# Spreading the layer-0 attention denominators in nodes0: alternating row groups of the PE array, a second copy of the inverses, and four PSUM banks

A Trainium2 kernel in raw Bass, reviewed for correctness before it was run.

## The reference

~~~python
import numpy as np
import jax
import jax.numpy as jnp
def _softmax(x, axis=-1):
    return jax.nn.softmax(x, axis=axis)
def _gelu(x):
    return jax.nn.gelu(x, approximate=True)
def _silu(x):
    return jax.nn.silu(x)
def _sigmoid(x):
    return jax.nn.sigmoid(x)
def _layernorm(x, axis=-1, eps=1e-05):
    m = jnp.mean(x, axis=axis, keepdims=True)
    v = jnp.var(x, axis=axis, keepdims=True)
    return (x - m) / jnp.sqrt(v + eps)
def _scatter_add(tgt, idx, src, axis=0):
    return tgt.at[idx].add(src)
def _segment_sum(src, seg, n):
    return jax.ops.segment_sum(src, seg, n)
kernel_name = 'mk_gnn_resnorm_d2_gnn_r8_0d7f06'
def setup_inputs(seed: int=0):
    np.random.seed(seed)
    _w = jnp.asarray
    def _rec_inputs():
        import jax
        import jax.numpy as jnp
        _gk = jax.random.key(seed)
        x = -0.000202 + 1 * jax.random.normal(jax.random.fold_in(_gk, 1), (12500, 128), jnp.float32)
        _s = jax.random.randint(jax.random.fold_in(_gk, 2), (100000,), 0, 12500, jnp.int32)
        _d = jax.random.randint(jax.random.fold_in(_gk, 3), (100000,), 0, 12500, jnp.int32)
        _loop = jnp.arange(12500, dtype=jnp.int32)
        src = jnp.concatenate([_s, _d, _loop])
        dst = jnp.concatenate([_d, _s, _loop])
        _o = jnp.argsort(dst, stable=True)
        src = src[_o]
        dst = dst[_o]
        edge_attr_128 = -4.21973e-05 + 0.999841 * jax.random.normal(jax.random.fold_in(_gk, 11), (212500, 128), jnp.float32)
        return (x, src, dst, edge_attr_128)
    x, src, dst, edge_attr_128 = _rec_inputs()
    def _L0_gnn_setup():
        import jax, jax.numpy as jnp
        import numpy as np
        NUM_HEADS = 8
        BN_EPS = 1e-05
        ATTN_EPS = 1e-06
        key = jax.random.key(seed)
        N, E, D = (6250, 75000, 128)
        ks = jax.random.split(key, 7)
        s = 1.0 / np.sqrt(D).astype(np.float32)
        return {'x': jax.random.normal(ks[0], (N, D), jnp.float32), 'edge_attr': jax.random.normal(ks[1], (E, D), jnp.float32), 'WQ': jax.random.normal(ks[2], (D, D), jnp.float32) * s, 'WK': jax.random.normal(ks[3], (D, D), jnp.float32) * s, 'WV': jax.random.normal(ks[4], (D, D), jnp.float32) * s, 'WE': jax.random.normal(ks[5], (D, D), jnp.float32) * s, 'bn_gamma': jnp.ones((D,), jnp.float32), 'bn_beta': jnp.zeros((D,), jnp.float32), 'edge_index': jax.random.randint(ks[6], (2, E), 0, N, dtype=jnp.int32)}
    _L0_gnn_all = _L0_gnn_setup()
    _L0_gnn_in = {k: v for k, v in _L0_gnn_all.items() if k in ('WQ', 'WK', 'WV', 'WE', 'bn_gamma', 'bn_beta')}
    del _L0_gnn_all
    def _L1_gnn_setup():
        import jax, jax.numpy as jnp
        import numpy as np
        NEG_SLOPE = 0.2
        BN_EPS = 1e-05
        SM_EPS = 1e-16
        def _bn_relu(h, gamma, beta):
            mu = h.mean(axis=0)
            var = ((h - mu) ** 2).mean(axis=0)
            return jax.nn.relu((h - mu) * jax.lax.rsqrt(var + BN_EPS) * gamma + beta)
        N, E, C = (6250, 100000, 128)
        key = jax.random.key(seed)
        ks = jax.random.split(key, 12)
        s = 1.0 / np.sqrt(C)
        return {'x': jax.random.normal(ks[0], (N, C), jnp.float32), 'edge_index': jax.random.randint(ks[1], (2, E), 0, N, jnp.int64), 'W': jax.random.uniform(ks[2], (C, C), jnp.float32, -s, s), 'att_src': jax.random.uniform(ks[3], (C,), jnp.float32, -s, s), 'att_dst': jax.random.uniform(ks[4], (C,), jnp.float32, -s, s), 'bias_gat': jnp.zeros((C,), jnp.float32), 'W1': jax.random.uniform(ks[5], (C, C), jnp.float32, -s, s), 'b1': jax.random.uniform(ks[6], (C,), jnp.float32, -s, s), 'g1': jnp.ones((C,), jnp.float32), 'be1': jnp.zeros((C,), jnp.float32), 'W2': jax.random.uniform(ks[7], (C, C), jnp.float32, -s, s), 'b2': jax.random.uniform(ks[8], (C,), jnp.float32, -s, s), 'g2': jnp.ones((C,), jnp.float32), 'be2': jnp.zeros((C,), jnp.float32)}
    _L1_gnn_all = _L1_gnn_setup()
    _L1_gnn_in = {k: v for k, v in _L1_gnn_all.items() if k in ('W', 'att_src', 'att_dst', 'bias_gat', 'W1', 'b1', 'g1', 'be1', 'W2', 'b2', 'g2', 'be2')}
    del _L1_gnn_all
    return {'x': x, 'src': src, 'dst': dst, 'edge_attr_128': edge_attr_128, 'L0_gnn_WQ': _L0_gnn_in['WQ'], 'L0_gnn_WK': _L0_gnn_in['WK'], 'L0_gnn_WV': _L0_gnn_in['WV'], 'L0_gnn_WE': _L0_gnn_in['WE'], 'L0_gnn_bn_gamma': _L0_gnn_in['bn_gamma'], 'L0_gnn_bn_beta': _L0_gnn_in['bn_beta'], 'L1_gnn_W': _L1_gnn_in['W'], 'L1_gnn_att_src': _L1_gnn_in['att_src'], 'L1_gnn_att_dst': _L1_gnn_in['att_dst'], 'L1_gnn_bias_gat': _L1_gnn_in['bias_gat'], 'L1_gnn_W1': _L1_gnn_in['W1'], 'L1_gnn_b1': _L1_gnn_in['b1'], 'L1_gnn_g1': _L1_gnn_in['g1'], 'L1_gnn_be1': _L1_gnn_in['be1'], 'L1_gnn_W2': _L1_gnn_in['W2'], 'L1_gnn_b2': _L1_gnn_in['b2'], 'L1_gnn_g2': _L1_gnn_in['g2'], 'L1_gnn_be2': _L1_gnn_in['be2']}
def reference(x, src, dst, edge_attr_128, L0_gnn_WQ, L0_gnn_WK, L0_gnn_WV, L0_gnn_WE, L0_gnn_bn_gamma, L0_gnn_bn_beta, L1_gnn_W, L1_gnn_att_src, L1_gnn_att_dst, L1_gnn_bias_gat, L1_gnn_W1, L1_gnn_b1, L1_gnn_g1, L1_gnn_be1, L1_gnn_W2, L1_gnn_b2, L1_gnn_g2, L1_gnn_be2):
    import jax
    import jax.numpy as jnp
    def _L0_gnn_ref(x, edge_attr, WQ, WK, WV, WE, bn_gamma, bn_beta, edge_index):
        import jax, jax.numpy as jnp
        import numpy as np
        NUM_HEADS = 8
        BN_EPS = 1e-05
        ATTN_EPS = 1e-06
        N, D = x.shape
        H = NUM_HEADS
        dh = D // H
        Q = (x @ WQ).reshape(N, H, dh)
        K = (x @ WK).reshape(N, H, dh)
        V = (x @ WV).reshape(N, H, dh)
        Eh = (edge_attr @ WE).reshape(-1, H, dh)
        src, dst = (edge_index[0], edge_index[1])
        score = K[src] * Q[dst] / jnp.sqrt(jnp.float32(dh)) * Eh
        score = jnp.exp(jnp.clip(score.sum(-1, keepdims=True), -5.0, 5.0))
        msg = V[src] * score
        wV = jax.ops.segment_sum(msg, dst, num_segments=N)
        Z = jax.ops.segment_sum(score, dst, num_segments=N)
        h_attn = (wV / (Z + ATTN_EPS)).reshape(N, D)
        h = x + h_attn
        mean = h.mean(axis=0)
        var = jnp.mean((h - mean) ** 2, axis=0)
        return (h - mean) * jax.lax.rsqrt(var + BN_EPS) * bn_gamma + bn_beta
    def _L1_gnn_ref(x, edge_index, W, att_src, att_dst, bias_gat, W1, b1, g1, be1, W2, b2, g2, be2):
        import jax, jax.numpy as jnp
        import numpy as np
        NEG_SLOPE = 0.2
        BN_EPS = 1e-05
        SM_EPS = 1e-16
        def _bn_relu(h, gamma, beta):
            mu = h.mean(axis=0)
            var = ((h - mu) ** 2).mean(axis=0)
            return jax.nn.relu((h - mu) * jax.lax.rsqrt(var + BN_EPS) * gamma + beta)
        N = x.shape[0]
        loops = jnp.arange(N, dtype=edge_index.dtype)
        src = jnp.concatenate([edge_index[0], loops])
        dst = jnp.concatenate([edge_index[1], loops])
        xl = x @ W
        a_src = xl @ att_src
        a_dst = xl @ att_dst
        e = jax.nn.leaky_relu(a_src[src] + a_dst[dst], NEG_SLOPE)
        m = jax.ops.segment_max(e, dst, num_segments=N)
        e = jnp.exp(e - m[dst])
        denom = jax.ops.segment_sum(e, dst, num_segments=N)
        alpha = e / (denom[dst] + SM_EPS)
        out = jax.ops.segment_sum(alpha[:, None] * xl[src], dst, num_segments=N) + bias_gat
        h = _bn_relu(out @ W1 + b1, g1, be1)
        h = _bn_relu(h @ W2 + b2, g2, be2)
        return h + x
    edge_index = jnp.stack([src, dst])
    x = _layernorm(x + _L0_gnn_ref(x, edge_attr_128, L0_gnn_WQ, L0_gnn_WK, L0_gnn_WV, L0_gnn_WE, L0_gnn_bn_gamma, L0_gnn_bn_beta, edge_index), axis=-1)
    x = _layernorm(x + _L1_gnn_ref(x, edge_index, L1_gnn_W, L1_gnn_att_src, L1_gnn_att_dst, L1_gnn_bias_gat, L1_gnn_W1, L1_gnn_b1, L1_gnn_g1, L1_gnn_be1, L1_gnn_W2, L1_gnn_b2, L1_gnn_g2, L1_gnn_be2), axis=-1)
    return x
_drawn_inputs = setup_inputs
def setup_inputs(seed=0):
    import zlib
    import numpy as np
    out = dict(_drawn_inputs(seed))
    spreads = {'L0_gnn_bn_gamma': (1.0, 0.2),
     'L0_gnn_bn_beta': (0.0, 0.1),
     'L1_gnn_bias_gat': (0.0, 0.8),
     'L1_gnn_g1': (1.0, 0.2),
     'L1_gnn_be1': (0.0, 0.279),
     'L1_gnn_g2': (1.0, 0.2),
     'L1_gnn_be2': (0.0, 0.1)}
    factors = {'L1_gnn_b1': 8.0, 'L1_gnn_b2': 8.0}
    for name, (base, spread) in spreads.items():
        noise = np.random.default_rng([zlib.crc32(name.encode()), seed]).standard_normal(out[name].shape)
        drawn = base * np.exp(spread * noise) if base else spread * noise
        out[name] = jnp.asarray(drawn.astype(out[name].dtype))
    for name, factor in factors.items():
        out[name] = (out[name] * factor).astype(out[name].dtype)
    return out
~~~

## The kernel before

This version passed the check below.

Parts that the change does not touch are left out, as marked.

~~~python
from contextlib import ExitStack
import concourse.bass as bass
from concourse import mybir
F32 = mybir.dt.float32
I32 = mybir.dt.int32
ALU = mybir.AluOpType
ACT = mybir.ActivationFunctionType
AX = mybir.AxisListType.X
P = 128
D = 128
H = 8
DH = D // H
N = 12500
E = 212500
G = 512
NG = -(-N // G)
NP = NG * G
T = G // P
NB = NP // P
CE = 512
K = CE // P
U, V = 8, 16
B = 8
STAGES = 4
NC = -(-(-(-E // CE)) // V) * V
CR = 104
CJ = NC // CR
W = 64
SG = N // NG
ROW1 = 132
LAST = E - (NC - 1) * CE
FAR_ROW = 32
SHIFTS = N // W + 1
FAR = 1.0e6
MASKED = -1.0e30
NORM_EPS = 1e-5
PIECES = ((0, 3), (3, 12), (12, NG))
DEN_PIECES = ((0, 2), (2, 9), (9, 17), (17, NG))
XK_PIECES = ((0, 2), (2, 6), (6, 11), (11, 18), (18, NG))
CLEAR_PIECES = ((0, 8), (8, 15), (15, 20), (20, NG))
LEAD = 2
DMA_LEAD = 16
ATTN_EPS = 1e-6
SM_EPS = 1e-16
ROW0 = 2 * D + H
SLOPE = 0.2
CLIP = 5.0
# ... lines 48 to 62 left out
def counted(nc, ctx, m, name):
    m["used"].append(ctx.enter_context(nc.semaphore(name)))
# ... lines 65 to 118 left out
def build(nc, xt, xk, src_cols, dst_rows, dst_cols, edges, weights, vectors, out):
    with ExitStack() as ctx:
        def sb(name, shape, dt=F32):
            return ctx.enter_context(nc.sbuf_tensor(name, shape, dt))
        def dram(name, shape, dt=F32):
            return nc.dram_tensor(name, shape, dt, kind="Internal").ap()
# ... lines 125 to 140 left out
        m["vec"] = sb("vec", [P, 11])
        m["ident"] = sb("ident", [P, P])
        m["iota"] = sb("iota", [P, W])
        m["shifts"] = sb("shifts", [P, SHIFTS])
        m["used"] = []
        m["passed"] = ctx.enter_context(nc.semaphore("passed"))
        m["rows_in"] = [ctx.enter_context(nc.semaphore(f"rows_in{i}")) for i in range(V)]
# ... lines 148 to 162 left out
def edges0(nc, m, xt, xk, src_cols, dst_rows, dst_cols, edges, weights, vectors):
    with ExitStack() as ctx:
        sem = lambda name: counted(nc, ctx, m, name)
        sb = lambda name, shape, dt=F32: ctx.enter_context(nc.sbuf_tensor(name, shape, dt))
        ps = lambda name, shape: ctx.enter_context(nc.psum_tensor(name, shape, F32))
        acc = m["acc"]
        kv_weights_in, weights_in, rows_in, cols_in = sem("kv_weights_in"), sem("weights_in"), sem("rows_in"), sem("cols_in")
        xk_in = [sem(f"xk_in{piece}") for piece in range(len(XK_PIECES))]
        base_ready, base_stored, base_back = sem("base_ready"), sem("base_stored"), sem("base_back")
        ident_zero, made, step, scratch_free = sem("ident_zero"), sem("made"), sem("pro_step"), sem("scratch_free")
# ... lines 173 to 225 left out
        def _(sp):
# ... lines 227 to 256 left out
            sp.wait_ge(base_stored, 32)
            sp.dma_start(m["base_row"][0:1, 0:NC], m["base_table"].unsqueeze(0)).then_inc(base_back, 16)
            sp.dma_start(m["base_row"][FAR_ROW:FAR_ROW + 1, 0:NC], m["far_table"].unsqueeze(0)).then_inc(base_back, 16)
            sp.dma_start(base_all_i[:], m["base_table"].partition_broadcast(P)).then_inc(base_back, 16)
            for g in range(9, NG - 4):
# ... lines 262 to 285 left out
        def _(pool):
            nc.gpsimd.memset(m["ident"][:], 0.0).then_inc(ident_zero, 1)
            pool.wait_ge(ident_zero, 1)
            nc.gpsimd.affine_select(out=m["ident"][:], in_=m["ident"][:], compare_op=ALU.not_equal, fill=1.0,
                                    base=0, pattern=[[-1, P]], channel_multiplier=1).then_inc(made, 1)
            nc.gpsimd.iota(m["iota"][:], pattern=[[1, W]], base=0, channel_multiplier=0,
# ... lines 292 to 321 left out
        def _(pe):
# ... lines 323 to 325 left out
            for g in range(NG):
                for piece, (first, end) in enumerate(XK_PIECES):
                    if g == first:
                        pe.wait_ge(xk_in[piece], 16)
# ... lines 330 to 393 left out
        def _(act):
            act.dma_start(m["w"][:, WK:WV + 1], weights[:, WK:WV + 1]).then_inc(kv_weights_in, 16)
            for piece, (first, end) in enumerate(XK_PIECES):
                act.dma_start(acc[:, 1, first * G:end * G], xk[:, first * G:end * G]).then_inc(xk_in[piece], 16)
                if piece == 1:
                    act.dma_start(m["w"][:, WQ], weights[:, WQ]).then_inc(weights_in, 16)
# ... lines 400 to 433 left out
        def _(dve):
# ... lines 435 to 444 left out
            dve.wait_ge(base_ready, 1)
            nc.vector.tensor_tensor(low, rows, base_f[0:CR, :].unsqueeze(2).to_broadcast([CR, CJ, CE]),
                                    ALU.subtract).then_inc(local_ready, 1)
            dve.wait_ge(weights_in, 48)
            nc.vector.tensor_scalar(m["w"][:, WQ], m["w"][:, WQ], DH ** -0.5, None, ALU.mult).then_inc(q_scaled, 1)
            dve.wait_ge(cols_in, 16)
            do(nc.vector.tensor_copy(m["dst_local"][:], cols_i))
# ... lines 452 to 454 left out
            do(nc.vector.tensor_tensor(m["dst_local"][:], m["dst_local"][:],
                                       base_all[:].unsqueeze(2).to_broadcast([P, NC, K]), ALU.subtract))
            reach = far_row[FAR_ROW:FAR_ROW + 1]
            do(nc.vector.tensor_copy(reach[:, 0:NC], m["base_row"][FAR_ROW:FAR_ROW + 1, 0:NC]))
# ... lines 459 to 463 left out
            nc.vector.tensor_tensor(line[:], line[:], fold[:], ALU.subtract).then_inc(line_split, 1)
            nc.vector.tensor_tensor(halves[:], m["ident"][:, 0:W], m["ident"][:, W:P], ALU.add).then_inc(halves_made, 1)
            lead(dve, [gated, added], LEAD)
            def one_hot(c, u):
# ... lines 468 to 474 left out
            def attend(c, u):
# ... lines 476 to 485 left out
                dve.wait_ge(gated, c + 1 + LEAD)
                nc.vector.tensor_reduce(score[:, b], prod[:].rearrange("p (h d) -> p h d", d=DH), AX,
                                        ALU.add).then_inc(mult, 1)
                dve.wait_ge(mult, c * 2 + 2)
                nc.vector.tensor_scalar(score[:, b], score[:, b], CLIP, -CLIP, ALU.min, ALU.max).then_inc(scored, 1)
            def value(c, u):
                dve.wait_ge(weighed, c + 1)
                values = kv[:, u, :, D:2 * D].rearrange("p k (h d) -> p k h d", d=DH)
                nc.vector.tensor_tensor(values, values, ps_weights.unsqueeze(3).to_broadcast([P, K, H, DH]),
                                        ALU.mult).then_inc(valued, 1)
            bases = base_registers(dve, regs, U, "dve0_base")
# ... lines 497 to 507 left out
            one_hot_turned(1, 1)
            for first, end in CLEAR_PIECES:
                dve.wait_ge(projected, 2 * end)
                nc.vector.memset(acc[:, 1, first * G:end * G], ATTN_EPS).then_inc(clear, 1)
            attend(0, 0)
            one_hot_turned(2, 2)
            value(0, 0)
            dve.wait_ge(clear, 1 + len(CLEAR_PIECES))
            def body(c, u, peeled):
                if u == 0:
# ... lines 518 to 527 left out
def far_windows0(nc, m, xt, src_cols, edges):
    with ExitStack() as ctx:
        sem = lambda name: counted(nc, ctx, m, name)
        sb = lambda name, shape, dt=F32: ctx.enter_context(nc.sbuf_tensor(name, shape, dt))
        ps = lambda name, shape: ctx.enter_context(nc.psum_tensor(name, shape, F32))
# ... lines 533 to 569 left out
        def _(pe):
            def body(c, j, visit):
# ... lines 572 to 574 left out
                for k in range(K):
                    nc.tensor.transpose(ps_hott[0:W, at(k, P)], hot[:, k], m["ident"][:])
                nc.tensor.matmul(ps_own[0:W, 0:D], xw[:], m["w"][:, WQ], start=True, stop=True).then_inc(turned, 1)
                pe.wait_ge(copied, visit)
# ... lines 579 to 602 left out
        def _(dve):
            dve.sem_inc(step, 4)
            def body(c, j, visit):
                do = Steps(dve, step, visit * 4).ordered
                do(nc.vector.tensor_tensor(nodes[:], m["iota"][:], m["shifts"][:, bass.ds(j, 1)].to_broadcast([P, W]),
                                           ALU.add))
                nc.vector.tensor_tensor(hot[:], m["dst_local"][:, bass.ds(c, 1), :].rearrange("p a k -> p (a k)")
                                        .unsqueeze(2).to_broadcast([P, K, W]),
                                        nodes[:].unsqueeze(1).to_broadcast([P, K, W]),
                                        ALU.is_equal).then_inc(hot_ready, 1)
                dve.wait_ge(spread, visit)
                dve.wait_ge(kv_in, visit * (16 * K))
                do(nc.vector.tensor_tensor(prod[:], ps_q[:], kv[:, :, 0:D], ALU.mult))
                do(nc.vector.tensor_tensor(prod[:], prod[:], ps_eh[:], ALU.mult))
                do(nc.vector.tensor_reduce(score[:], prod[:].rearrange("p k (h d) -> p (k h) d", d=DH), AX, ALU.add))
                nc.vector.tensor_scalar(score[:], score[:], CLIP, -CLIP, ALU.min, ALU.max).then_inc(scored, 1)
                dve.wait_ge(weighed, visit)
                values = kv[:, :, D:2 * D].rearrange("p k (h d) -> p k h d", d=DH)
                nc.vector.tensor_tensor(values, values, pex[:].unsqueeze(3).to_broadcast([P, K, H, DH]),
                                        ALU.mult).then_inc(valued, 1)
                base = window_base(nc, dve, m, c, j)
                window, weights = m["acc"][:, 0, bass.ds(base, W)], m["acc"][0:H, 1, bass.ds(base, W)]
                dve.wait_ge(summed, visit)
                nc.vector.tensor_tensor(weights, weights, ps_sum[0:H, W:2 * W], ALU.add).then_inc(added, 1)
                nc.vector.tensor_tensor(window, window, ps_sum[:, 0:W], ALU.add).then_inc(added, 1)
                dve.wait_ge(added, visit * 2)
            over_far_windows(dve, m, body)
def batch_norm_scale(nc, do, mv, rstd, scale, shift, gamma, beta):
    do(nc.vector.tensor_tensor(scale, rstd, gamma, ALU.mult))
    do(nc.vector.tensor_tensor(shift, mv[:, 0:1], scale, ALU.mult))
    return nc.vector.tensor_tensor(shift, beta, shift, ALU.subtract)
def moments(nc, do, hold, y, stats, mv):
    for k in range(T):
        last = nc.vector.bn_stats(stats[:, k], y[:, k])
    do(last)
    hold()
    for k in range(T):
        last = nc.vector.bn_aggr(mv[:, k], stats[:, k])
    do(last)
    return nc.vector.tensor_scalar(mv[:, :, 1], mv[:, :, 1], NORM_EPS, None, ALU.add)
def one_over_deviation(nc, out, var, power):
    return nc.gpsimd.tensor_tensor(out, var, power, ALU.pow)
def nodes0(nc, m, xt):
    with ExitStack() as ctx:
        done_with, m["used"] = m["used"], []
        sem = lambda name: counted(nc, ctx, m, name)
        sb = lambda name, shape, dt=F32: ctx.enter_context(nc.sbuf_tensor(name, shape, dt))
        ps = lambda name, shape: ctx.enter_context(nc.psum_tensor(name, shape, F32))
        xt_in = [sem(f"xt_in{piece}") for piece in range(len(PIECES))]
        prepared, wt_turned, wt_copied, wa_made, wa_ready = (sem("prepared"), sem("wt_turned"), sem("wt_copied"),
                                                             sem("wa_made"), sem("wa_ready"))
        den_out = [sem(f"den_out{piece}") for piece in range(len(DEN_PIECES))]
        inv_back = [sem(f"inv_back{piece}") for piece in range(len(DEN_PIECES))]
        inverted, inv_spread, heads_made = sem("inverted"), sem("inv_spread"), sem("heads_made")
        divided, h_ready, counted_slices = sem("h_divided"), sem("h_ready"), sem("counted_slices")
        h_step, bn_var, bn_dev = sem("h_step"), sem("bn_var"), sem("bn_dev")
        scale_ready, shift_ready, ct_made, ct_ready = sem("scale_ready"), sem("shift_ready"), sem("ct_made"), sem("ct_ready")
        y_ready, centred, sq_ready, yc_ready = sem("y_ready"), sem("y_centred"), sem("sq_ready"), sem("yc_ready")
        var_made, ln_var, ln_dev = sem("var_made"), sem("ln_var"), sem("ln_dev")
        rows_made, scaled, aside = sem("rows_made"), sem("rows_scaled"), sem("logits_aside")
        row_out = [sem(f"row_out{s}") for s in range(4)]
        acc, third, vec, w = m["acc"], m["third"], m["vec"], m["w"]
        rate, both = m["rate"], m["both"]
        inv = sb("inv", [P, NP * H // P])
        heads = sb("heads", [H, D])
        stats = sb("bn_slices", [P, NG, 6])
        mv, scale, shift = sb("bn_mv", [P, 2]), sb("bn_scale", [P, 1]), sb("bn_shift", [P, 1])
        dev, ct = sb("bn_dev", [P, 1]), sb("centred_shift", [P, 1])
        w1gt = sb("w1gt", [P, D])
        waug = sb("waug", [P, ROW1])
        centre_w = sb("centre_w", [P, P])
        over_d = sb("over_d", [P, 1])
        y = sb("y", [P, 4, G])
        sq = sb("sq", [P, 2, G])
        lvar = sb("lvar", [P, 2, T])
        xl = sb("xl", [P, 4, T, ROW1])
        ps_rows = ps("ps_rows", [P, 4, 512])
        ps_wide = ps("ps_wide", [P, 2, G])
        ps_small = ps("ps_small", [P, 2, 512])
        ps_xl = ps_rows.rearrange("p b (k d) -> p (b k) d", d=2 * D)
        table = m["xl_table"].rearrange("(g k p) d -> g p k d", k=T, p=P)
        den_part = [acc[0:H, 1, first * G:end * G].rearrange("h (a n) -> h a n", a=DH) for first, end in DEN_PIECES]
        inv_part = [inv[:, first * G // DH:end * G // DH] for first, end in DEN_PIECES]
        block = ctx.enter_context(nc.Block())
        @block.sync
        def _(sp):
            for piece in range(len(DEN_PIECES)):
                sp.dma_start(inv_part[piece], den_part[piece]).then_inc(den_out[piece], 16)
            for piece, (first, end) in enumerate(PIECES):
                sp.wait_ge(inv_back[piece], 16)
                sp.dma_start(third[:, first * G:end * G], xt[:, first * G:end * G]).then_inc(xt_in[piece], 16)
            for finished in done_with:
                sp.sem_clear(finished)
            for g in range(NG):
                sp.wait_ge(scaled, g + 1)
                sp.dma_start(table[g], xl[:, g % 4]).then_inc(row_out[g % 4], 16)
            for s in range(4):
                sp.wait_ge(row_out[s], 16 * ((NG + 3 - s) // 4))
        @block.gpsimd
        def _(pool):
            for piece, (first, end) in enumerate(PIECES):
                pool.wait_ge(xt_in[piece], 16)
                for g in range(first, end):
                    pool.wait_ge(divided, g + 1)
                    nc.gpsimd.tensor_tensor(acc[:, 0, at(g, G)], acc[:, 0, at(g, G)], third[:, at(g, G)],
                                            ALU.add).then_inc(h_ready, 1)
            pool.wait_ge(bn_var, 1)
            one_over_deviation(nc, dev[:], mv[:, 1:2], m["power"][:, 0:1]).then_inc(bn_dev, 1)
            def put_aside(g):
                pool.wait_ge(scaled, g + 1)
                nc.gpsimd.tensor_copy(both[:, at(g, T)], xl[:, g % 4, :, D:D + 2]).then_inc(aside, 1)
            for g in range(NG):
                pool.wait_ge(ln_var, g + 1)
                one_over_deviation(nc, rate[:, at(g, T)], lvar[:, g % 2], m["power"][:]).then_inc(ln_dev, 1)
                if g >= 2:
                    put_aside(g - 2)
            put_aside(NG - 2)
            put_aside(NG - 1)
            pool.wait_ge(aside, NG)
        @block.tensor
        def _(pe):
            nc.tensor.matmul(ps_wide[:, 0, 0:D], w[:, W1G], m["ident"][:], start=True, stop=True).then_inc(wt_turned, 1)
            def spread_inv(g):
                if g >= 2:
                    pe.wait_ge(divided, g - 1)
                nc.tensor.matmul(ps_wide[:, g % 2], heads[:], acc[0:H, 1, at(g, G)], start=True, stop=True).then_inc(inv_spread, 1)
            pe.wait_ge(wt_copied, 1)
            nc.tensor.matmul(ps_small[:, 1, 0:2], w1gt[:], vec[:, ASRC:ADST + 1], start=True, stop=True).then_inc(wa_made, 1)
            pe.wait_ge(heads_made, 1)
            for piece, (first, end) in enumerate(DEN_PIECES):
                pe.wait_ge(inv_back[piece], 16)
                for g in range(first, end):
                    spread_inv(g)
            pe.wait_ge(shift_ready, 1)
            pe.wait_ge(wa_ready, 1)
            def centre(g):
                pe.wait_ge(y_ready, g + 1)
                if g >= 2:
                    pe.wait_ge(yc_ready, g - 1)
                nc.tensor.matmul(ps_wide[:, g % 2], centre_w[:], y[:, g % 4], start=True, stop=True).then_inc(centred, 1)
            def variance(g):
                pe.wait_ge(sq_ready, g + 1)
                if g >= 2:
                    pe.wait_ge(ln_var, g - 1)
                for k in range(T):
                    mm = nc.tensor.matmul(ps_small[:, g % 2, k:k + 1], sq[:, g % 2, at(k, P)], over_d[:], start=True, stop=True)
                mm.then_inc(var_made, 1)
            def multiply(g):
                pe.wait_ge(yc_ready, g + 1)
                if g >= 2:
                    pe.wait_ge(scaled, g - 1)
                for k in range(T):
                    mm = nc.tensor.matmul(ps_xl[:, g % 2 * T + k, 0:ROW1], third[:, at(g * T + k, P)], waug[:],
                                          start=True, stop=True)
                mm.then_inc(rows_made, 1)
            centre(0)
            nc.tensor.matmul(ps_small[:, 0, 0:1], centre_w[:], shift[:], start=True, stop=True).then_inc(ct_made, 1)
            centre(1)
            pe.wait_ge(ct_ready, 1)
            variance(0)
            for g in range(NG):
                multiply(g)
                if exists(g + 2):
                    centre(g + 2)
                if exists(g + 1):
                    variance(g + 1)
        @block.scalar
        def _(act):
            act.wait_ge(wt_turned, 1)
            nc.scalar.copy(w1gt[:], ps_wide[:, 0, 0:D]).then_inc(wt_copied, 1)
            for piece in range(len(DEN_PIECES)):
                act.wait_ge(inverted, piece + 1)
                act.dma_start(den_part[piece], inv_part[piece]).then_inc(inv_back[piece], 16)
            act.wait_ge(ct_ready, 1)
            for g in range(NG):
                act.wait_ge(centred, g + 1)
                if g >= 2:
                    act.wait_ge(var_made, g - 1)
                nc.scalar.activation(sq[:, g % 2], ps_wide[:, g % 2], ACT.Square, bias=ct[:]).then_inc(sq_ready, 1)
                nc.scalar.activation(third[:, at(g, G)], ps_wide[:, g % 2], ACT.Identity, bias=ct[:]).then_inc(yc_ready, 1)
        @block.vector
        def _(dve):
            do = Steps(dve, h_step).ordered
            nc.vector.tensor_copy(heads[:].rearrange("p (b d) -> p b d", d=DH),
                                  m["ident"][0:H, 0:H].unsqueeze(2).to_broadcast([H, H, DH])).then_inc(heads_made, 1)
            nc.vector.memset(over_d[:], 1.0 / D).then_inc(prepared, 1)
            nc.vector.tensor_scalar(centre_w[:], m["ident"][:], 1.0 / D, None, ALU.subtract).then_inc(prepared, 1)
            do(nc.vector.memset(waug[:], 0.0))
            do(nc.vector.tensor_copy(waug[:, 0:D], w[:, W1G]))
            def invert(piece):
                dve.wait_ge(den_out[piece], 16)
                nc.vector.reciprocal(inv_part[piece], inv_part[piece]).then_inc(inverted, 1)
            def divide(g):
                part = acc[:, 0, at(g, G)]
                dve.wait_ge(inv_spread, g + 1)
                nc.vector.tensor_tensor(part, part, ps_wide[:, g % 2], ALU.mult).then_inc(divided, 1)
            def slice_stats(g):
                dve.wait_ge(h_ready, g + 1)
                nc.vector.bn_stats(stats[:, g], acc[:, 0, at(g, SG)]).then_inc(counted_slices, 1)
            for piece in range(3):
                invert(piece)
            dve.wait_ge(wa_made, 1)
            nc.vector.tensor_copy(waug[:, D:D + 2], ps_small[:, 1, 0:2]).then_inc(wa_ready, 1)
            for g in range(NG):
                if g == 4:
                    invert(3)
                divide(g)
                if g >= 2:
                    slice_stats(g - 2)
            slice_stats(NG - 2)
            slice_stats(NG - 1)
            dve.wait_ge(counted_slices, NG)
            do(nc.vector.bn_aggr(mv[:], stats[:].rearrange("p g s -> p (g s)")))
            nc.vector.tensor_scalar(mv[:, 1:2], mv[:, 1:2], NORM_EPS, None, ALU.add).then_inc(bn_var, 1)
            dve.wait_ge(bn_dev, 1)
            nc.vector.tensor_tensor(scale[:], dev[:], vec[:, GAMMA0:GAMMA0 + 1], ALU.mult).then_inc(scale_ready, 1)
            dve.wait_ge(scale_ready, 1)
            def add_x(g):
                if g >= 4:
                    dve.wait_ge(centred, g - 3)
                nc.vector.scalar_tensor_tensor(y[:, g % 4], acc[:, 0, at(g, G)], scale[:], third[:, at(g, G)], ALU.mult,
                                               ALU.add).then_inc(y_ready, 1)
            def add_eps(g):
                dve.wait_ge(var_made, g + 1)
                if g >= 2:
                    dve.wait_ge(ln_dev, g - 1)
                nc.vector.tensor_scalar(lvar[:, g % 2], ps_small[:, g % 2, 0:T], NORM_EPS, None, ALU.add).then_inc(ln_var, 1)
            def scale_rows(g):
                dve.wait_ge(ln_dev, g + 1)
                dve.wait_ge(rows_made, g + 1)
                if g >= 4:
                    dve.wait_ge(row_out[g % 4], 16 * (g // 4))
                    dve.wait_ge(aside, g - 3)
                nc.vector.tensor_tensor(xl[:, g % 4], ps_xl[:, at(g % 2, T), 0:ROW1],
                                        rate[:, at(g, T)].unsqueeze(2).to_broadcast([P, T, ROW1]), ALU.mult).then_inc(scaled, 1)
            do(nc.vector.tensor_tensor(shift[:], mv[:, 0:1], scale[:], ALU.mult))
            nc.vector.tensor_tensor(shift[:], vec[:, BETA0:BETA0 + 1], shift[:], ALU.subtract).then_inc(shift_ready, 1)
            add_x(0)
            dve.wait_ge(ct_made, 1)
            nc.vector.tensor_copy(ct[:], ps_small[:, 0, 0:1]).then_inc(ct_ready, 1)
            add_x(1)
# ... lines 844 to 851 left out
def edges1(nc, m, src_cols):
    with ExitStack() as ctx:
        sem = lambda name: ctx.enter_context(nc.semaphore(name))
        sb = lambda name, shape, dt=F32: ctx.enter_context(nc.sbuf_tensor(name, shape, dt))
        ps = lambda name, shape: ctx.enter_context(nc.psum_tensor(name, shape, F32))
# ... lines 857 to 943 left out
        def _(pe):
            lead(pe, [summed], LEAD)
            nc.tensor.matmul(ps_tops[0:NB, 0, 0:P], both[:, :, 1], m["ident"][:], start=True, stop=True).then_inc(ad_turned, 1)
            def spread_rate(g):
                if g >= 2:
                    pe.wait_ge(x1_ready, g - 1)
                for k in range(T):
                    mm = nc.tensor.matmul(ps_lg[:, g % 2, at(k, P)], rate[:, g * T + k:g * T + k + 1].to_broadcast([P, P]),
                                          m["ident"][:], start=True, stop=True)
                mm.then_inc(rate_spread, 1)
            def spread_self(g):
# ... lines 955 to 957 left out
                for k in range(T):
                    mm = nc.tensor.matmul(ps_lg[:, 2 + g % 2, at(k, P)],
                                          self_logit[:, g * T + k:g * T + k + 1].to_broadcast([P, P]),
                                          m["ident"][:], start=True, stop=True)
                mm.then_inc(self_spread, 1)
            def turn_row(g):
# ... lines 964 to 976 left out
            def turn_top(c, u):
                pe.wait_ge(largest, c + 1)
                nc.tensor.matmul(ps_top[0:W, u % 2, 0:P], top[:, u % 2], m["ident"][:], start=True, stop=True).then_inc(turned, 1)
            def spread_max(c, u):
                pe.wait_ge(column, c + 1)
                mm = nc.tensor.matmul(ps_max[:, u % 2, 0:W], col[:, u % 2:u % 2 + 1].to_broadcast([W, P]),
                                      m["ident"][0:W, 0:W], start=True, stop=True)
                if isinstance(c, int) and c == NC - 1:
                    mm.then_inc(turned, 1)
# ... lines 986 to 1049 left out
        def _(dve):
# ... lines 1051 to 1073 left out
            def find_off(c, u):
# ... lines 1075 to 1077 left out
                nc.vector.tensor_tensor(off[:], m["dst_local"][:, bass.ds(c, 1), :].rearrange("p a k -> p (a k)")
                                        .unsqueeze(2).to_broadcast([P, K, W]),
                                        ps_iota.unsqueeze(1).to_broadcast([P, K, W]),
                                        ALU.not_equal).then_inc(off_ready, 1)
            def mask(c, u):
# ... lines 1083 to 1103 left out
            def shift(c, u, running):
                b = u % 2
                dve.wait_ge(max_step, c + 1)
                nc.vector.tensor_tensor(drop[:, b], running, newm[:, b], ALU.subtract)
                nc.vector.tensor_tensor(lg[:, u % 4], lg[:, u % 4], newm[:, b].unsqueeze(1).to_broadcast([P, K, W]),
                                        ALU.subtract).then_inc(shifted, 1)
            def sum_slots(c, u):
# ... lines 1111 to 1113 left out
            def rescale(c, u, j):
                window = acc[:, 0:2, bass.ds(known_base(nc, dve, bases[j]), W)]
                dve.wait_ge(weighed, c + 1 + LEAD)
                nc.vector.tensor_tensor(window, window, fade[:, u % 4].unsqueeze(1).to_broadcast([P, 2, W]),
                                        ALU.mult).then_inc(rescaled, 1)
                return window
# ... lines 1120 to 1158 left out
def far_windows1(nc, m, src_cols):
    with ExitStack() as ctx:
        sem = lambda name: ctx.enter_context(nc.semaphore(name))
        sb = lambda name, shape, dt=F32: ctx.enter_context(nc.sbuf_tensor(name, shape, dt))
        ps = lambda name, shape: ctx.enter_context(nc.psum_tensor(name, shape, F32))
# ... lines 1164 to 1198 left out
        def _(pe):
            pe.wait_ge(ones_set, 1)
            def body(c, j, visit):
                pe.wait_ge(largest, visit)
                alone(pe, m["passed"])
                nc.tensor.transpose(ps_top[0:W, 0:P], top[:], m["ident"][:]).then_inc(turned, 1)
                pe.wait_ge(column, visit)
                nc.tensor.matmul(ps_max[:, 0:W], col[:].to_broadcast([W, P]), m["ident"][0:W, 0:W],
                                 start=True, stop=True).then_inc(spread, 1)
                pe.wait_ge(weighed, visit)
# ... lines 1209 to 1229 left out
        def _(dve):
            nc.vector.memset(ones[:], 1.0).then_inc(ones_set, 1)
            dve.sem_inc(step, 6)
            def body(c, j, visit):
                do = Steps(dve, step, visit * 6).ordered
                do(nc.vector.tensor_tensor(nodes[:], m["iota"][:], m["shifts"][:, bass.ds(j, 1)].to_broadcast([P, W]),
                                           ALU.add))
                do(nc.vector.tensor_tensor(off[:], m["dst_local"][:, bass.ds(c, 1), :].rearrange("p a k -> p (a k)")
                                           .unsqueeze(2).to_broadcast([P, K, W]),
                                           nodes[:].unsqueeze(1).to_broadcast([P, K, W]), ALU.not_equal))
                dve.wait_ge(summed_logit, visit)
                do(nc.vector.scalar_tensor_tensor(lg[:], lg[:], SLOPE, lg[:], ALU.mult, ALU.max))
# ... lines 1242 to 1249 left out
                nc.vector.tensor_tensor(drop[:], running, newm[:], ALU.subtract)
                nc.vector.tensor_tensor(lg[:], lg[:], newm[:].unsqueeze(1).to_broadcast([P, K, W]),
                                        ALU.subtract).then_inc(shifted, 1)
                window = acc[:, 0:2, bass.ds(base, W)]
                dve.wait_ge(weighed, visit)
                do(nc.vector.tensor_tensor(window, window, fade[:].unsqueeze(1).to_broadcast([P, 2, W]), ALU.mult))
                dve.wait_ge(summed, visit)
                nc.vector.tensor_tensor(window, window, ps_sum[:, 0:2 * W].rearrange("p (a w) -> p a w", w=W),
# ... lines 1258 to 1260 left out
def nodes1(nc, m, out):
    with ExitStack() as ctx:
        sem = lambda name: ctx.enter_context(nc.semaphore(name))
        sb = lambda name, shape, dt=F32: ctx.enter_context(nc.sbuf_tensor(name, shape, dt))
        ps = lambda name, shape: ctx.enter_context(nc.psum_tensor(name, shape, F32))
        acc, vec, w, third = m["acc"], m["vec"], m["w"], m["third"]
        den_out, den_in, inv_out = sem("den1_out"), sem("den1_in"), sem("inv1_out")
        inv_in = [sem(f"inv1_in{piece}") for piece in range(len(PIECES))]
        x1_in = [sem(f"x1_in{piece}") for piece in range(len(PIECES))]
        bias_made, bias_ready = sem("bias_made"), sem("bias_ready")
        den_step, inverted, centres_made = sem("den_step"), sem("inverted1"), sem("centres_made")
        lin1, divided, stat1 = sem("lin1"), sem("divided1"), sem("stat1")
        relu_ready, lin2, even_out, odd_out, stat2 = (sem("relu_ready"), sem("lin2"), sem("even_out"), sem("odd_out"),
                                                      sem("stat2"))
# ... lines 1275 to 1295 left out
        def _(sp):
            sp.dma_start(m["den_row1"].unsqueeze(0), acc[0:1, 1, :]).then_inc(den_out, 16)
            sp.wait_ge(den_out, 16)
            sp.dma_start(den[:], m["den_row1"].rearrange("(p n) -> p n", p=P)).then_inc(den_in, 16)
            sp.wait_ge(inverted, 1)
            sp.dma_start(m["inv_row1"].rearrange("(p n) -> p n", p=P), den[:]).then_inc(inv_out, 16)
            sp.wait_ge(inv_out, 16)
            for piece, (first, end) in enumerate(PIECES):
                sp.dma_start(acc[:, 1, first * G:end * G],
                             m["inv_row1"][first * G:end * G].partition_broadcast(P)).then_inc(inv_in[piece], 16)
            for piece, (first, end) in enumerate(PIECES):
                sp.wait_ge(inv_in[piece], 16)
                sp.dma_start(third[:, first * G:end * G], m["x1t_table"][:, first * G:end * G]).then_inc(x1_in[piece], 16)
            for g in range(NG):
                sp.wait_ge(normed, g + 1)
# ... lines 1311 to 1324 left out
        def _(pe):
            nc.tensor.matmul(ps_bias[:, 0:1], w[:, WM1], vec[:, BGAT:BGAT + 1], start=True, stop=True).then_inc(bias_made, 1)
            for g in range(NG):
                if g >= 4:
                    pe.wait_ge(divided, g - 3)
                nc.tensor.matmul(ps_lin[:, g % 4, 0:SG], w[:, WM1], acc[:, 0, at(g, SG)], start=True, stop=True).then_inc(lin1, 1)
            pe.wait_ge(divided, NG)
            for g in range(NG):
                pe.wait_ge(relu_ready, g + 1)
# ... lines 1334 to 1340 left out
            for g in range(NG):
                for piece, (first, end) in enumerate(PIECES):
                    if g == first:
                        pe.wait_ge(x1_in[piece], 16)
# ... lines 1345 to 1388 left out
        def _(dve):
            dve.wait_ge(bias_made, 1)
            nc.vector.tensor_tensor(bias[:], ps_bias[:, 0:1], vec[:, B1:B1 + 1], ALU.add).then_inc(bias_ready, 1)
            nc.vector.tensor_scalar(centre1[:], m["ident"][:], 1.0 / D, None, ALU.subtract).then_inc(centres_made, 1)
            nc.vector.tensor_scalar(centre2[:], m["ident"][:], 1.0 / D, 2.0, ALU.subtract, ALU.mult).then_inc(centres_made, 1)
            dve.wait_ge(den_in, 16)
            nc.vector.tensor_scalar(den[:], den[:], SM_EPS, None, ALU.add).then_inc(den_step, 1)
            dve.wait_ge(den_step, 1)
            nc.vector.reciprocal(den[:], den[:]).then_inc(inverted, 1)
            do = Steps(dve, bn_step).ordered
            def divide(g):
                dve.wait_ge(lin1, g + 1)
                nc.vector.tensor_tensor(acc[:, 0, at(g, SG)], ps_lin[:, g % 4, 0:SG], acc[:, 1, at(g, SG)],
                                        ALU.mult).then_inc(divided, 1)
            def first_stats(g):
                dve.wait_ge(divided, g + 1)
                nc.vector.bn_stats(stats[:, g], acc[:, 0, at(g, SG)]).then_inc(stat1, 1)
            for g in range(NG):
# ... lines 1407 to 1465 left out
_WEIGHTS = ["L0_gnn_WQ", "L0_gnn_WK", "L0_gnn_WV", "L0_gnn_WE", "L1_gnn_W", "L1_gnn_W1", "L1_gnn_W2"]
_VECTORS = ["L0_gnn_bn_gamma", "L0_gnn_bn_beta", "L1_gnn_att_src", "L1_gnn_att_dst", "L1_gnn_bias_gat", "L1_gnn_b1",
            "L1_gnn_g1", "L1_gnn_be1", "L1_gnn_b2", "L1_gnn_g2", "L1_gnn_be2"]
def kernel(**inputs):
# ... lines 1470 to 1487 left out
    args = [nc.dram_tensor(f"in_{n}", a.shape, mybir.dt.from_np(a.dtype), kind="ExternalInput").ap()
            for n, a in arrays.items()]
    out = nc.dram_tensor("out", (NP, D), F32, kind="ExternalOutput").ap()
# ... lines 1491 to 1494 left out
~~~

## The change

The matmul that spreads the inverted denominators of 8 heads over 128 partitions uses only 8 rows of the PE array. The change keeps a second copy of the inverses and of the `heads` selector at partitions 64 to 71, so that even and odd node groups use different row groups and neighbouring matmuls can overlap. The products go to the four banks of `ps_rows`, idle at that time, so PE may run four groups ahead of the divisions instead of two. The idle sync queue writes the second copy beside the scalar queue's first.

~~~diff
--- before.py
+++ after.py
@@ -663,9 +663,9 @@
         row_out = [sem(f"row_out{s}") for s in range(4)]
         acc, third, vec, w = m["acc"], m["third"], m["vec"], m["w"]
         rate, both = m["rate"], m["both"]
         inv = sb("inv", [P, NP * H // P])
-        heads = sb("heads", [H, D])
+        heads = sb("heads", [W + H, D])
         stats = sb("bn_slices", [P, NG, 6])
         mv, scale, shift = sb("bn_mv", [P, 2]), sb("bn_scale", [P, 1]), sb("bn_shift", [P, 1])
         dev, ct = sb("bn_dev", [P, 1]), sb("centred_shift", [P, 1])
         w1gt = sb("w1gt", [P, D])
@@ -681,16 +681,20 @@
         ps_small = ps("ps_small", [P, 2, 512])
         ps_xl = ps_rows.rearrange("p b (k d) -> p (b k) d", d=2 * D)
         table = m["xl_table"].rearrange("(g k p) d -> g p k d", k=T, p=P)
         den_part = [acc[0:H, 1, first * G:end * G].rearrange("h (a n) -> h a n", a=DH) for first, end in DEN_PIECES]
+        twin_part = [acc[W:W + H, 1, first * G:end * G].rearrange("h (a n) -> h a n", a=DH) for first, end in DEN_PIECES]
         inv_part = [inv[:, first * G // DH:end * G // DH] for first, end in DEN_PIECES]
         block = ctx.enter_context(nc.Block())
         @block.sync
         def _(sp):
             for piece in range(len(DEN_PIECES)):
                 sp.dma_start(inv_part[piece], den_part[piece]).then_inc(den_out[piece], 16)
+            for piece in range(len(DEN_PIECES)):
+                sp.wait_ge(inverted, piece + 1)
+                sp.dma_start(twin_part[piece], inv_part[piece]).then_inc(inv_back[piece], 16)
             for piece, (first, end) in enumerate(PIECES):
-                sp.wait_ge(inv_back[piece], 16)
+                sp.wait_ge(inv_back[piece], 32)
                 sp.dma_start(third[:, first * G:end * G], xt[:, first * G:end * G]).then_inc(xt_in[piece], 16)
             for finished in done_with:
                 sp.sem_clear(finished)
             for g in range(NG):
@@ -722,16 +726,17 @@
         @block.tensor
         def _(pe):
             nc.tensor.matmul(ps_wide[:, 0, 0:D], w[:, W1G], m["ident"][:], start=True, stop=True).then_inc(wt_turned, 1)
             def spread_inv(g):
-                if g >= 2:
-                    pe.wait_ge(divided, g - 1)
-                nc.tensor.matmul(ps_wide[:, g % 2], heads[:], acc[0:H, 1, at(g, G)], start=True, stop=True).then_inc(inv_spread, 1)
+                side = slice(g % 2 * W, g % 2 * W + H)
+                if g >= 4:
+                    pe.wait_ge(divided, g - 3)
+                nc.tensor.matmul(ps_rows[:, g % 4], heads[side], acc[side, 1, at(g, G)], start=True, stop=True).then_inc(inv_spread, 1)
             pe.wait_ge(wt_copied, 1)
             nc.tensor.matmul(ps_small[:, 1, 0:2], w1gt[:], vec[:, ASRC:ADST + 1], start=True, stop=True).then_inc(wa_made, 1)
-            pe.wait_ge(heads_made, 1)
+            pe.wait_ge(heads_made, 2)
             for piece, (first, end) in enumerate(DEN_PIECES):
-                pe.wait_ge(inv_back[piece], 16)
+                pe.wait_ge(inv_back[piece], 32)
                 for g in range(first, end):
                     spread_inv(g)
             pe.wait_ge(shift_ready, 1)
             pe.wait_ge(wa_ready, 1)
@@ -782,10 +787,12 @@
                 nc.scalar.activation(third[:, at(g, G)], ps_wide[:, g % 2], ACT.Identity, bias=ct[:]).then_inc(yc_ready, 1)
         @block.vector
         def _(dve):
             do = Steps(dve, h_step).ordered
-            nc.vector.tensor_copy(heads[:].rearrange("p (b d) -> p b d", d=DH),
-                                  m["ident"][0:H, 0:H].unsqueeze(2).to_broadcast([H, H, DH])).then_inc(heads_made, 1)
+            for side in (0, W):
+                nc.vector.tensor_copy(heads[side:side + H].rearrange("p (b d) -> p b d", d=DH),
+                                      m["ident"][side:side + H, side:side + H].unsqueeze(2)
+                                      .to_broadcast([H, H, DH])).then_inc(heads_made, 1)
             nc.vector.memset(over_d[:], 1.0 / D).then_inc(prepared, 1)
             nc.vector.tensor_scalar(centre_w[:], m["ident"][:], 1.0 / D, None, ALU.subtract).then_inc(prepared, 1)
             do(nc.vector.memset(waug[:], 0.0))
             do(nc.vector.tensor_copy(waug[:, 0:D], w[:, W1G]))
@@ -794,9 +801,9 @@
                 nc.vector.reciprocal(inv_part[piece], inv_part[piece]).then_inc(inverted, 1)
             def divide(g):
                 part = acc[:, 0, at(g, G)]
                 dve.wait_ge(inv_spread, g + 1)
-                nc.vector.tensor_tensor(part, part, ps_wide[:, g % 2], ALU.mult).then_inc(divided, 1)
+                nc.vector.tensor_tensor(part, part, ps_rows[:, g % 4], ALU.mult).then_inc(divided, 1)
             def slice_stats(g):
                 dve.wait_ge(h_ready, g + 1)
                 nc.vector.bn_stats(stats[:, g], acc[:, 0, at(g, SG)]).then_inc(counted_slices, 1)
             for piece in range(3):
~~~

## The check

The check is the build for the chip, then a run in the instruction-level simulator with its race detector on. The run must end, and the outputs must be finite and agree with the reference within bounds. The ways it can end:

A. it passes
B. a data race: two accesses to the same memory (SBUF, PSUM or DRAM) that nothing orders, a PSUM bank conflict among them
C. a semaphore race: a wait that different increments can meet, or an increment or clear that is not ordered with a wait and can change what the wait sees
D. deadlock or hang: instructions wait on each other for ever, whether the build finds the cycle, the simulator stops, or the run times out
E. NaN or inf turns up in an output or on the way
F. wrong values: finite, but they differ from the reference by more than the check allows
G. a read of memory that was never written or still holds another tile's data, or an access out of bounds
H. the build refuses the kernel: no space, an operand or instruction that the hardware rules do not allow, or a check of the builder such as low-precision accumulation
I. the chip stops the program with an error

## The review, before the run

**PSUM.** `ps_rows` is [P, 4, 512] fp32, one bank per index.
- `spread_inv(g)` writes bank `g % 4` and, from g = 4, waits `divided >= g - 3`. That means group g-4, the bank's last reader, is done. `divide(g)` waits `inv_spread >= g + 1`. Safe.
- Neighbouring groups use different row groups but also different banks. Two row tiles with outstanding writes never share a bank unless `divided` separates them.
- `multiply(0)` reuses banks 0 and 1 through `ps_xl`. PE first passes `shift_ready`, which DVE raises only after `counted_slices` reaches NG, hence after every divide. Safe.
- `ps_wide` bank 0 holds the turned W1G until ACT copies it. PE waits `wt_copied` long before `centre(0)`. Safe.

**Operands.** `g % 2 * W` is 0 or 64.
- Both matmul operands use the same slice, 8 rows starting at 0 or 64, which are legal row-tile starts.
- `heads` grows to 72 rows. Rows 8 to 63 are never written and never read.
- `m["ident"][64:72, 64:72]` is again an 8x8 identity, so the selector is right. `heads_made` gets two increments and PE waits 2.

**Second copy.** `twin_part` has the shape of `den_part`, 64 partitions further on. Both copies only read `inv_part`. The old bytes of `acc[64:72, 1]` are not read in the nodes0 code shown. edges1 must already reset this half of `acc`, because rows 0 to 7 held inverses before the change too.

**`inv_back`.** Each piece gets 16 from ACT and 16 from SP. Both waiters ask for 32, which only the two transfers together can meet. No semaphore race.

**Order on the sync queue.** This place deserves the least trust. SP runs in order:
1. It issues four `den_out` loads.
2. The new loop does `sp.wait_ge(inverted, piece + 1)` for all four pieces.
3. Only then does it issue the `third` loads that raise `xt_in`.

So no `xt_in` transfer starts before `inverted` reaches 4.

DVE supplies `inverted`. It calls `invert` for pieces 0, 1 and 2 up front, giving 3. The fourth call is `if g == 4: invert(3)` inside the group loop. Tracing that loop:
- Twins 0 to 2 need only `inverted >= 3`, so `inv_back[0]` and `inv_back[1]` reach 32. PE spreads groups 0 to 3.
- g = 0 and g = 1: `divide` passes.
- g = 2: `divide(2)` passes, then `slice_stats(0)` waits `h_ready >= 1`.
- `h_ready` comes from Pool, whose first instruction for piece 0 is `pool.wait_ge(xt_in[piece], 16)`.
- `xt_in[0]` comes from SP, which is held at `inverted >= 4`.
- `inverted` 4 comes from DVE at g = 4, and DVE is held at g = 2.

The cycle is DVE → Pool → SP → DVE. ACT cannot break it. It also waits for `inverted >= 4` before its fourth copy, and it loads no `third`. PE goes on to group 6, where it needs `divided >= 3`. That passes after `divide(2)`. Group 7 needs `divided >= 4` and stops. No timing avoids this, since every wait is in program order.

The old code had no such edge. SP waited on `inv_back[0..2]`, which need only inverts 0 to 2, so `xt_in[0]` arrived before piece 3 was inverted. Issuing the piece-3 twin after the three `third` loads would remove the cycle.

Nothing should fail sooner. The new operands look legal, and the accesses made before the stall are ordered.

Chances: A 2%, B 2%, C 1%, D 91%, E 0.5%, F 1%, G 0.5%, H 2%, I 0%.

Forecast: D

## The result

The version deadlocked.

~~~text
DeadlockException: Deadlock detected!
simulate(): machine quiescent with 25 timeline(s) still parked — deadlock:
  core 0 I-3812: parked on SemWait { wait: SyncWait { sync_type: semaphore, id: 202, ant_name: Some("inverted"), wait_mode: sem_ge_imm, wait_value: Some(4), wait_reg: None }, receive_overhead_ns: 0 }
  core 0 I-3945: parked on SemWait { wait: SyncWait { sync_type: semaphore, id: 186, ant_name: Some("xt_in0"), wait_mode: sem_ge_imm, wait_value: Some(16), wait_reg: None }, receive_overhead_ns: 8 }
  core 0 I-4119: parked on DeviceAcquire { device: Engine { engine: PE, component: WAIT_STAGE }, role: OTHER, parts: DeviceParts { mask: 65535, mode: 0 } }
  core 0 I-4119: parked on SemWait { wait: SyncWait { sync_type: semaphore, id: 205, ant_name: Some("h_divided"), wait_mode: sem_ge_imm, wait_value: Some(4), wait_reg: None }, receive_overhead_ns: 29 }
  core 0 I-4121: parked on DeviceAcquire { device: Engine { engine: PE, component: WAIT_STAGE }, role: OTHER, parts: DeviceParts { mask: 65535, mode: 0 } }
  core 0 I-4123: parked on DeviceAcquire { device: Engine { engine: PE, component: WAIT_STAGE }, role: OTHER, parts: DeviceParts { mask: 65535, mode: 0 } }
  core 0 I-4540: parked on SemWait { wait: SyncWait { sync_type: semaphore, id: 202, ant_name: Some("inverted"), wait_mode: sem_ge_imm, wait_value: Some(4), wait_reg: None }, receive_overhead_ns: 4 }
  core 0 I-4665: parked on SemWait { wait: SyncWait { sync_type: semaphore, id: 206, ant_name: Some("h_ready"), wait_mode: sem_ge_imm, wait_value: Some(1), wait_reg: None }, receive_overhead_ns: 7 }
  core 0 I-4667: parked on DeviceAcquire { device: Engine { engine: DVE, component: WAIT_STAGE }, role: OTHER, parts: DeviceParts { mask: 65535, mode: 0 } }
  core 0 I-4669: parked on DeviceAcquire { device: Engine { engine: DVE, component: WAIT_STAGE }, role: OTHER, parts: DeviceParts { mask: 65535, mode: 0 } }
  core 0 I-4671: parked on DeviceAcquire { device: Engine { engine: DVE, component: WAIT_STAGE }, role: OTHER, parts: DeviceParts { mask: 65535, mode: 0 } }
  core 0 I-4673: parked on DeviceAcquire { device: Engine { engine: DVE, component: WAIT_STAGE }, role: OTHER, parts: DeviceParts { mask: 65535, mode: 0 } }
  core 0 I-4675: parked on DeviceAcquire { device: Engine { engine: DVE, component: WAIT_STAGE }, role: OTHER, parts: DeviceParts { mask: 65535, mode: 0 } }
  core 0 I-4677: parked on DeviceAcquire { device: Engine { engine: DVE, component: WAIT_STAGE }, role: OTHER, parts: DeviceParts { mask: 65535, mode: 0 } }
[cut]
~~~

## The repair

A later version passed the same check. Against the failing version:

~~~diff
--- before.py
+++ after.py
@@ -683,22 +683,26 @@
         table = m["xl_table"].rearrange("(g k p) d -> g p k d", k=T, p=P)
         den_part = [acc[0:H, 1, first * G:end * G].rearrange("h (a n) -> h a n", a=DH) for first, end in DEN_PIECES]
         twin_part = [acc[W:W + H, 1, first * G:end * G].rearrange("h (a n) -> h a n", a=DH) for first, end in DEN_PIECES]
         inv_part = [inv[:, first * G // DH:end * G // DH] for first, end in DEN_PIECES]
         block = ctx.enter_context(nc.Block())
         @block.sync
         def _(sp):
             for piece in range(len(DEN_PIECES)):
                 sp.dma_start(inv_part[piece], den_part[piece]).then_inc(den_out[piece], 16)
-            for piece in range(len(DEN_PIECES)):
+            def return_twin(piece):
                 sp.wait_ge(inverted, piece + 1)
                 sp.dma_start(twin_part[piece], inv_part[piece]).then_inc(inv_back[piece], 16)
+            for piece in range(3):
+                return_twin(piece)
             for piece, (first, end) in enumerate(PIECES):
+                if piece == 1:
+                    return_twin(3)
                 sp.wait_ge(inv_back[piece], 32)
                 sp.dma_start(third[:, first * G:end * G], xt[:, first * G:end * G]).then_inc(xt_in[piece], 16)
             for finished in done_with:
                 sp.sem_clear(finished)
             for g in range(NG):
                 sp.wait_ge(scaled, g + 1)
                 sp.dma_start(table[g], xl[:, g % 4]).then_inc(row_out[g % 4], 16)
             for s in range(4):
                 sp.wait_ge(row_out[s], 16 * ((NG + 3 - s) // 4))
~~~

## Why

The fault is the order of instructions on the sync queue in `nodes0`. The failing version put this loop, over all four pieces, in front of the loads of `third`:

- `for piece in range(len(DEN_PIECES)):`
- `sp.wait_ge(inverted, piece + 1)`
- `sp.dma_start(twin_part[piece], inv_part[piece]).then_inc(inv_back[piece], 16)`

**Code order on each engine**
- SP: four `den_out` loads, then waits `inverted` 1, 2, 3 and 4, then the `third` load that raises `xt_in[0]`.
- DVE: `for piece in range(3):` / `invert(piece)` raises `inverted` to 3. The fourth `invert` comes later, behind `if g == 4:` in the group loop. In that loop trips 0 and 1 only divide. Trip 2 does `divide(2)` and then `slice_stats(0)`, which waits `h_ready` 1.
- Pool: its first wait is `pool.wait_ge(xt_in[piece], 16)` for piece 0. All its increments of `h_ready` follow that wait.

**The cycle**
1. SP's wait for `inverted` 4 stands before the load that raises `xt_in[0]`, so Pool waits for SP.
2. Pool's `h_ready` increments stand behind its `xt_in[0]` wait, so DVE waits for Pool in trip 2.
3. DVE's fourth increment of `inverted` stands behind that, in trip 4, so SP waits for DVE.

**The message shows each member**
- `xt_in0` at 16 has one waiter in the code shown, which is Pool.
- `h_ready` at 1 is asked for, in the code shown, only by `slice_stats(0)`. Other DVE instructions are parked on the engine's wait stage.
- `inverted` at 4 appears twice. The code has two waits of that value, one on SP and one on ACT. The excerpt does not label which line is which.

ACT is only held up, because nothing in the cycle needs its fourth copy. PE is also only held up. Instruction I-4119 is parked on `h_divided` 4, and `pe.wait_ge(divided, g - 3)` gives 4 at g = 7. DVE had issued divides 0, 1 and 2, so `divided` stops at 3.

**The repair** has two parts that matter:
- `for piece in range(3):` / `return_twin(piece)` keeps in front only the three twins whose inverses DVE makes before its group loop.
- `if piece == 1:` / `return_twin(3)` puts the fourth twin after the piece-0 load of `third`.

With these, `xt_in[0]` needs only `inverted` 3 and `inv_back[0]` at 32. Pool can then do groups 0 to 2, since `PIECES[0]` is (0, 3), and `h_ready` reaches 3. DVE needs only 2 before trip 4, for `slice_stats(0)` and `slice_stats(1)`. So `invert(3)` runs, SP sends the fourth twin, and the later loads follow. Later in trip 4 DVE needs `h_ready` 3, which piece 0 gives, and in trip 5 it needs `h_ready` 4, which Pool gives after `xt_in[1]`. By then SP is no longer held.

This cures the fault, because the edge from `xt_in[0]` to `inverted` 4 is gone. The helper `return_twin` only wraps the same two lines. The repair leaves alone the second row group, the wider `heads`, the four banks of `ps_rows`, the `divided` threshold and the waits of 32. All of these are in the version that passed.

The evidence does not settle why the fourth twin was placed before the piece-1 load. Placing it after all three loads would also break the cycle (no run of that order is shown). Nothing shown tells whether the change is faster.

## On a chip

It would hang a chip as well: each engine meets its waits in program order, and no timing supplies the fourth `inverted`. This rests on the code, and on the page "Debugging Trainium Hangs" of the Trainium skill, which lists an unsatisfiable set of semaphore waits among the causes of kernel hangs; no chip run is shown.

## The review in hindsight

The review was right. The deciding step was to ask, for each of the four trips of the new SP loop, where DVE makes that increment: three before the group loop, and the fourth at "`if g == 4: invert(3)`". It then walked DVE trip by trip and found `slice_stats(0)` in trip 2 waiting on Pool, which waits on a load that SP had not yet issued.

Its side count was confirmed too. It said that PE stops at group 7 for want of `divided >= 4`, and the tool shows PE parked on `h_divided` 4.

One step was weaker than it was written: "edges1 must already reset this half of `acc`, because rows 0 to 7 held inverses before the change too." That infers rows 64 to 71 from rows 0 to 7 in a phase whose body is partly left out above. It did no harm: the repaired version writes the same rows and passed.

Its suggested repair puts the fourth twin after all three `third` loads. The shown repair puts it after the first. Both cut the same edge, but a run is reported here only for the shown one.

## What to carry to other kernels

When a wait is added to an in-order queue, list everything behind it on that queue and ask whether the engine that must satisfy the wait depends on any of it. Check every trip of the added loop separately: here three of the four increments came early and the last came from the middle of another engine's loop. A queue that looks idle may hold later transfers that others need, so place work that depends on a late increment behind whatever that increment itself needs.
